# Reordered start-up loads and weight folds, and a rearranged tail of the block loop in a fused conditional-MLP kernel (trn2)

A Trainium2 kernel in Tile, reviewed for correctness before it was run.

## The reference

~~~python
import numpy as np
import jax
import jax.numpy as jnp
def _softmax(x, axis=-1):
    return jax.nn.softmax(x, axis=axis)
def _gelu(x):
    return jax.nn.gelu(x, approximate=True)
def _silu(x):
    return jax.nn.silu(x)
def _sigmoid(x):
    return jax.nn.sigmoid(x)
def _layernorm(x, axis=-1, eps=1e-05):
    m = jnp.mean(x, axis=axis, keepdims=True)
    v = jnp.var(x, axis=axis, keepdims=True)
    return (x - m) / jnp.sqrt(v + eps)
def _scatter_add(tgt, idx, src, axis=0):
    return tgt.at[idx].add(src)
def _segment_sum(src, seg, n):
    return jax.ops.segment_sum(src, seg, n)
kernel_name = 'mk_cond_seq_d1_seqx_r2_a9e13e'
def setup_inputs(seed: int=0):
    np.random.seed(seed)
    _w = jnp.asarray
    def _rec_inputs():
        import jax
        import jax.numpy as jnp
        _rk = jax.random.key(seed)
        x = 7.22e-05 + 1 * jax.random.normal(jax.random.fold_in(_rk, 1), (2, 2048, 512), jnp.float32)
        _lenS = 2048 - jax.random.randint(jax.random.fold_in(_rk, 7), (2,), 0, max(1, 2048 // 4) + 1, jnp.int32)
        _lenS2 = 2048 - jax.random.randint(jax.random.fold_in(_rk, 8), (2,), 0, max(1, 2048 // 4) + 1, jnp.int32)
        cond_1024 = 0.0061147 + 1.02565 * jax.random.normal(jax.random.fold_in(_rk, 11), (2, 512), jnp.float32)
        return (x, cond_1024)
    x, cond_1024 = _rec_inputs()
    def _L0_cond_setup():
        import jax, jax.numpy as jnp
        import numpy as np
        DIM = 512
        FF_MULT = 2
        EPS = 1e-06
        def _ln(x):
            mu = jnp.mean(x, axis=-1, keepdims=True)
            var = jnp.mean(jnp.square(x - mu), axis=-1, keepdims=True)
            return (x - mu) * jax.lax.rsqrt(var + EPS)
        key = jax.random.key(seed)
        ks = jax.random.split(key, 12)
        b, n, d = (4, 1024, DIM)
        h = FF_MULT * d
        s = lambda fan_in: 1.0 / np.sqrt(fan_in)
        return {'x': jax.random.normal(ks[0], (b, n, d), jnp.float32), 't': jax.random.normal(ks[1], (b, d), jnp.float32), 'ada_w': jax.random.normal(ks[2], (d, 6 * d), jnp.float32) * s(d), 'ada_b': jnp.zeros((6 * d,), jnp.float32), 'ssm_w1': jax.random.normal(ks[3], (d, d), jnp.float32) * s(d), 'ssm_b1': jnp.zeros((d,), jnp.float32), 'ssm_w2': jax.random.normal(ks[4], (d, d), jnp.float32) * s(d), 'ssm_b2': jnp.zeros((d,), jnp.float32), 'ff_w1': jax.random.normal(ks[5], (d, h), jnp.float32) * s(d), 'ff_b1': jnp.zeros((h,), jnp.float32), 'ff_w2': jax.random.normal(ks[6], (h, d), jnp.float32) * s(h), 'ff_b2': jnp.zeros((d,), jnp.float32)}
    _L0_cond_all = _L0_cond_setup()
    _L0_cond_in = {k: v for k, v in _L0_cond_all.items() if k in ('ada_w', 'ada_b', 'ssm_w1', 'ssm_b1', 'ssm_w2', 'ssm_b2', 'ff_w1', 'ff_b1', 'ff_w2', 'ff_b2')}
    del _L0_cond_all
    return {'x': x, 'cond_1024': cond_1024, 'L0_cond_ada_w': _L0_cond_in['ada_w'], 'L0_cond_ada_b': _L0_cond_in['ada_b'], 'L0_cond_ssm_w1': _L0_cond_in['ssm_w1'], 'L0_cond_ssm_b1': _L0_cond_in['ssm_b1'], 'L0_cond_ssm_w2': _L0_cond_in['ssm_w2'], 'L0_cond_ssm_b2': _L0_cond_in['ssm_b2'], 'L0_cond_ff_w1': _L0_cond_in['ff_w1'], 'L0_cond_ff_b1': _L0_cond_in['ff_b1'], 'L0_cond_ff_w2': _L0_cond_in['ff_w2'], 'L0_cond_ff_b2': _L0_cond_in['ff_b2']}
def reference(x, cond_1024, L0_cond_ada_w, L0_cond_ada_b, L0_cond_ssm_w1, L0_cond_ssm_b1, L0_cond_ssm_w2, L0_cond_ssm_b2, L0_cond_ff_w1, L0_cond_ff_b1, L0_cond_ff_w2, L0_cond_ff_b2):
    import jax
    import jax.numpy as jnp
    def _L0_cond_ref(x, t, ada_w, ada_b, ssm_w1, ssm_b1, ssm_w2, ssm_b2, ff_w1, ff_b1, ff_w2, ff_b2):
        import jax, jax.numpy as jnp
        import numpy as np
        DIM = 512
        FF_MULT = 2
        EPS = 1e-06
        def _ln(x):
            mu = jnp.mean(x, axis=-1, keepdims=True)
            var = jnp.mean(jnp.square(x - mu), axis=-1, keepdims=True)
            return (x - mu) * jax.lax.rsqrt(var + EPS)
        emb = jnp.dot(jax.nn.silu(t), ada_w) + ada_b
        shift_msa, scale_msa, gate_msa, shift_mlp, scale_mlp, gate_mlp = jnp.split(emb, 6, axis=-1)
        norm = _ln(x) * (1.0 + scale_msa[:, None]) + shift_msa[:, None]
        h = jax.nn.gelu(jnp.dot(norm, ssm_w1) + ssm_b1, approximate=False)
        ssm_out = jnp.dot(h, ssm_w2) + ssm_b2
        x = x + gate_msa[:, None] * ssm_out
        norm2 = _ln(x) * (1.0 + scale_mlp[:, None]) + shift_mlp[:, None]
        hf = jax.nn.gelu(jnp.dot(norm2, ff_w1) + ff_b1, approximate=True)
        ff_out = jnp.dot(hf, ff_w2) + ff_b2
        x = x + gate_mlp[:, None] * ff_out
        return x
    x = _L0_cond_ref(x, cond_1024, L0_cond_ada_w, L0_cond_ada_b, L0_cond_ssm_w1, L0_cond_ssm_b1, L0_cond_ssm_w2, L0_cond_ssm_b2, L0_cond_ff_w1, L0_cond_ff_b1, L0_cond_ff_w2, L0_cond_ff_b2)
    return x
_drawn_inputs = setup_inputs
def setup_inputs(seed=0):
    import zlib
    import numpy as np
    out = dict(_drawn_inputs(seed))
    spreads = {'L0_cond_ada_b': (0.0, 0.1),
     'L0_cond_ssm_b1': (0.0, 0.1),
     'L0_cond_ssm_b2': (0.0, 0.1),
     'L0_cond_ff_b1': (0.0, 0.1),
     'L0_cond_ff_b2': (0.0, 0.1)}
    factors = {}
    for name, (base, spread) in spreads.items():
        noise = np.random.default_rng([zlib.crc32(name.encode()), seed]).standard_normal(out[name].shape)
        drawn = base * np.exp(spread * noise) if base else spread * noise
        out[name] = jnp.asarray(drawn.astype(out[name].dtype))
    for name, factor in factors.items():
        out[name] = (out[name] * factor).astype(out[name].dtype)
    return out
~~~

## The kernel before

This version passed the check below.

~~~python
from contextlib import ExitStack
import concourse.bass as bass
import concourse.tile as tile
from concourse import mybir
from concourse._compat import with_exitstack
from concourse.masks import make_identity
F32 = mybir.dt.float32
AF = mybir.ActivationFunctionType
ALU = mybir.AluOpType
EPS = 1e-06
@with_exitstack
def kernel_body(
    ctx: ExitStack,
    tc: tile.TileContext,
    x: bass.AP,
    cond: bass.AP,
    ada_w: bass.AP,
    ada_b: bass.AP,
    w1: bass.AP,
    b1: bass.AP,
    w2: bass.AP,
    b2: bass.AP,
    fw1: bass.AP,
    fb1: bass.AP,
    fw2: bass.AP,
    fb2: bass.AP,
    out: bass.AP,
):
    nc = tc.nc
    P = 128
    B, N, D = x.shape
    H = fw1.shape[1]
    KD = D // P
    KH = H // P
    C = 4
    TB = C * P
    HT = TB // 2
    NBLK = B * N // TB
    PER_B = N // TB
    NADA = ada_w.shape[1] // D
    const = ctx.enter_context(tc.tile_pool(name="const", bufs=1))
    big = ctx.enter_context(tc.tile_pool(name="big", bufs=8))
    sums = ctx.enter_context(tc.tile_pool(name="sums", bufs=5))
    work = ctx.enter_context(tc.tile_pool(name="work", bufs=1))
    small = ctx.enter_context(tc.tile_pool(name="small", bufs=3))
    ps_t = ctx.enter_context(tc.tile_pool(name="ps_t", bufs=2, space=bass.MemoryType.PSUM))
    ps_g = ctx.enter_context(tc.tile_pool(name="ps_g", bufs=2, space=bass.MemoryType.PSUM))
    ctx.enter_context(tc.manual_schedule())
    x_blk = x.flatten_outer_dims().rearrange("(i p c) d -> i p c d", p=P, c=C)
    out_blk = out.flatten_outer_dims().rearrange("(i p c) d -> i p c d", p=P, c=C)
    G = 32
    IDLE = 6
    R_COND, R_ADA = 0, B * KD
    R_B1 = R_ADA + NADA * KD
    R_FB1 = R_B1 + KD
    ROWS = R_FB1 + KH
    def big_tile(name):
        return big.tile([P, KD, D], F32, tag="big", name=name)
    xs = {}
    def load_x(i, pieces=1):
        xs[i] = big_tile(f"x_{i}")
        for s in range(pieces):
            c = slice(s * C // pieces, (s + 1) * C // pieces)
            nc.sync.dma_start(out=xs[i][:, c, :], in_=x_blk[i][:, c, :])
    ada = {}
    def load_ada(g):
        ada[g] = big_tile(f"ada_{g}")
        nc.sync.dma_start(
            out=ada[g], in_=ada_w[:, g * D : (g + 1) * D].rearrange("(k p) n -> p k n", p=P)
        )
    def load_w(name, w, t=None):
        if t is None:
            t = const.tile([P, w.shape[0] // P, w.shape[1]], F32, tag=name, name=name)
        nc.sync.dma_start(out=t, in_=w.rearrange("(k p) n -> p k n", p=P))
        return t
    def load_row(t, row):
        nc.sync.dma_start(out=t, in_=row.unsqueeze(0).to_broadcast([P, D]))
        return t
    rows = const.tile([ROWS, P], F32, tag="rows", name="rows")
    nc.scalar.dma_start(out=rows[R_COND:R_ADA, :], in_=cond.rearrange("b (k p) -> (b k) p", p=P))
    nc.scalar.dma_start(out=rows[R_ADA:R_B1, :], in_=ada_b.rearrange("(k p) -> k p", p=P))
    nc.scalar.dma_start(out=rows[R_B1:R_FB1, :], in_=b1.rearrange("(k p) -> k p", p=P))
    nc.scalar.dma_start(out=rows[R_FB1:ROWS, :], in_=fb1.rearrange("(k p) -> k p", p=P))
    ident = const.tile([P, P], F32, tag="ident", name="ident")
    make_identity(nc, ident)
    load_x(0, 2)
    load_ada(0)
    load_ada(1)
    w1_sb = load_w("w1", w1)
    load_ada(2)
    brows = big_tile("brows")
    nc.gpsimd.memset(brows[:, :2, :], 0.0)
    for n, g in enumerate((2, 5)):
        nc.scalar.dma_start(
            out=brows[:B, n, :], in_=ada_b[g * D : (g + 1) * D].unsqueeze(0).to_broadcast([B, D])
        )
    w2_sb = load_w("w2", w2)
    load_x(1)
    load_ada(3)
    load_ada(4)
    b2_bc = work.tile([P, D], F32, tag="gb", name="gb2_0", bufs=2)
    load_row(b2_bc, b2)
    fw1_sb = load_w("fw1", fw1)
    def ada_rows(g, bias=None, pa=None):
        if pa is None:
            pa = ps_g.tile([P, D], F32, tag="x", name=f"pada_{g}")
        for k in range(KD):
            nc.tensor.matmul(
                pa[k * G : (k + 1) * G, :],
                silu[:, k, :],
                ada[g][:, k, :],
                start=True,
                stop=True,
                tile_position=(0, k * G),
            )
        t = work.tile([P, D], F32, tag="tmp", name=f"adarows_{g}", bufs=4)
        if bias is None:
            nc.scalar.activation(t, pa, AF.Identity)
        else:
            nc.vector.tensor_tensor(t, pa, bias, ALU.add)
        return t
    mods = {}
    def modulation(g0, part, sums_g):
        m = const.tile([P, KD, B], F32, tag=f"mod_{g0}_{part}", name=f"mod_{g0}_{part}")
        pm = ps_t.tile([P, 512], F32, tag="t", name=f"pmod_{g0}_{part}")
        pv = pm[:, : KD * B].rearrange("p (j b) -> p j b", b=B)
        for n in range(KD):
            nc.tensor.matmul(
                pv[:, n, :], sums_g[:, n * P : (n + 1) * P], pick, start=True, stop=True
            )
        bias = colsT[:, R_ADA + (g0 + part) * KD : R_ADA + (g0 + part + 1) * KD]
        nc.vector.tensor_tensor(m, pv, bias.unsqueeze(2).to_broadcast([P, KD, B]), ALU.add)
        mods[g0, part] = m
    gate = {}
    def gates(g, b, sums_g):
        pg = ps_t.tile([P, D], F32, tag="t", name=f"pgate_{g}_{b}")
        nc.tensor.matmul(pg, pick_bc[:, b, :], sums_g, start=True, stop=True)
        gate[g, b] = pg
        if b:
            gate[g, b] = work.tile([P, D], F32, tag="gate", name=f"gate_{g}_{b}", bufs=2)
            nc.scalar.activation(gate[g, b], pg, AF.Identity)
    def quarters(lo, hi, a, b):
        return {"11": lo[:, :, a], "12": hi[:, :, a], "21": lo[:, :, b], "22": hi[:, :, b]}
    def sums_of_first(q, s, eng):
        return [
            lambda: eng.tensor_tensor(s[1], q["11"], q["21"], ALU.subtract),
            lambda: eng.tensor_tensor(q["21"], q["21"], q["22"], ALU.add),
            lambda: eng.tensor_tensor(s[0], q["21"], q["11"], ALU.subtract),
            lambda: eng.tensor_tensor(s[2], q["12"], s[0], ALU.subtract),
        ]
    def sums_of_second(q, s, eng, last=None):
        last = last or eng
        return [
            lambda: eng.tensor_tensor(s[1], q["22"], q["12"], ALU.subtract),
            lambda: eng.tensor_tensor(q["12"], q["12"], q["11"], ALU.subtract),
            lambda: eng.tensor_tensor(s[0], q["22"], q["12"], ALU.subtract),
            lambda: last.tensor_tensor(s[2], q["21"], s[0], ALU.subtract),
        ]
    def first_operands(q, s):
        return {"P1": q["11"], "P2": q["12"], "P3": s[2], "P4": q["22"], "P5": q["21"], "P6": s[0], "P7": s[1]}
    def second_operands(q, s):
        return {"P1": q["11"], "P2": q["21"], "P3": q["22"], "P4": s[2], "P5": q["12"], "P6": s[0], "P7": s[1]}
    def thirds(t):
        return [t[:, j] for j in range(3)]
    def weight_of_first(name, w_sb):
        K, M = w_sb.shape[1], w_sb.shape[2]
        s = thirds(const.tile([P, 3, K // 2, M // 2], F32, tag=f"{name}_s", name=f"{name}_s"))
        lo, hi = w_sb[:, : K // 2, :], w_sb[:, K // 2 :, :]
        q = quarters(lo, hi, slice(0, M // 2), slice(M // 2, M))
        return first_operands(q, s), sums_of_first(q, s, nc.gpsimd)
    w2_s, fw2_s = [
        const.tile([P, 3, w.shape[0] // P // 2, D // 2], F32, tag=f"{n}_s", name=f"{n}_s")
        for n, w in (("w2", w2), ("fw2", fw2))
    ]
    def weight_of_second(w_sb, s, gt, engs):
        K = w_sb.shape[1]
        def fold(k):
            engs[k % len(engs)].tensor_tensor(w_sb[:, k, :], w_sb[:, k, :], gt, ALU.mult)
        ops = [lambda k=k: fold(k) for k in range(K)]
        lo, hi = w_sb[:, : K // 2, :], w_sb[:, K // 2 :, :]
        q = {
            "11": lo[:, :, : D // 2],
            "12": lo[:, :, D // 2 :],
            "21": hi[:, :, : D // 2],
            "22": hi[:, :, D // 2 :],
        }
        s = thirds(s)
        return second_operands(q, s), ops + sums_of_second(q, s, nc.gpsimd)
    Q = P // C
    ORDER = ("P1", "P2", "P6", "P5", "P7", "P3", "P4")
    BANK = {"P1": "y", "P6": "y", "P7": "y", "P4": "y", "P2": "x", "P5": "v", "P3": "v"}
    def group(name, kdim, lhs, rhs, after, hooks, parted=(), order=ORDER):
        ps = {}
        for p in order:
            b = BANK[p]
            fresh = b not in ps
            if fresh:
                ps[b] = ps_g.tile([P, 2, HT], F32, tag=b, name=f"p{b}_{name}")
            for j in range(2):
                for k in range(kdim):
                    nc.tensor.matmul(
                        ps[b][:, j, :],
                        lhs(p, j, k),
                        rhs(p, j, k),
                        start=(fresh and j == 0 and k == 0),
                        stop=(p in ("P2", "P3", "P4") and k == kdim - 1),
                        skip_group_check=True,
                    )
                if p in parted:
                    after(p, ps, slice(j, j + 1))
            if p not in parted:
                after(p, ps, slice(0, 2))
            for op in hooks.get(p, ()):
                op()
    def hook(hooks, places, ops):
        for n, op in enumerate(ops):
            hooks.setdefault(places[min(n, len(places) - 1)], []).append(op)
    def tmp(name):
        return work.tile([P, 2, HT], F32, tag="tmp", name=name, bufs=4)
    class Norm:
        def __init__(self, i, which):
            self.i, self.which, self.name = i, which, f"{which}_{i}"
            self.xn = {}
        def stats(self):
            n = self.name
            self.mv = small.tile([P, C, nc.vector.BN_AGGR_DIM], F32, tag="mv", name=f"mv{n}")
            def op(c):
                st = small.tile([P, nc.vector.BN_STATS_DIM], F32, tag="st", name=f"st{n}_{c}")
                nc.vector.bn_stats(st, xs[self.i][:, c, :])
                nc.vector.bn_aggr(self.mv[:, c, :], st)
            return [lambda c=c: op(c) for c in range(C)]
        def scales(self):
            n, v = self.name, nc.gpsimd
            ve = small.tile([P, C], F32, tag="ve", name=f"ve{n}")
            v.tensor_scalar(ve, self.mv[:, :, 1], EPS, None, ALU.add)
            r = small.tile([P, C], F32, tag="r", name=f"r{n}")
            v.tensor_tensor(r, ve, minus_half, ALU.pow)
            e = small.tile([P, C], F32, tag="e", name=f"e{n}")
            v.tensor_tensor(e, r, r, ALU.mult)
            v.tensor_tensor(e, e, ve, ALU.mult)
            v.tensor_scalar(e, e, -0.5, 1.5, ALU.mult, ALU.add)
            self.rstd = small.tile([P, C], F32, tag="rstd", name=f"rstd{n}")
            v.tensor_tensor(self.rstd, r, e, ALU.mult)
            self.nmr = small.tile([P, C], F32, tag="nmr", name=f"nmr{n}")
            v.tensor_tensor(self.nmr, self.mv[:, :, 0], self.rstd, ALU.mult)
            v.tensor_scalar(self.nmr, self.nmr, -1.0, None, ALU.mult)
        def blocks(self):
            return work.tile([P, C, KD, C, Q], F32, tag="blocks", name=f"blocks{self.name}")
        def normal(self, c, eng=None, on_pe=False):
            if c == 0:
                self.nT = big_tile(f"nT{self.name}")
                self.xn = self.blocks().rearrange("p m k c q -> p m (k c q)") if on_pe else self.nT
            t = self.xn[:, c, :]
            x_c = xs[self.i][:, c, :]
            if eng is None:
                nc.scalar.activation(
                    t, x_c, AF.Identity, bias=self.nmr[:, c : c + 1], scale=self.rstd[:, c : c + 1]
                )
            else:
                eng.tensor_scalar(
                    t, x_c, self.rstd[:, c : c + 1], self.nmr[:, c : c + 1], ALU.mult, ALU.add
                )
        def turn(self, c):
            if c == 0:
                self.bl = self.blocks()
            nc.vector.transpose(
                self.bl[:, :, :, c, :].rearrange("p m k q -> p k m q"),
                self.nT[:, c, :].rearrange("p (k m q) -> p k m q", k=KD, m=C),
            )
        def move(self):
            for a in range(C):
                for m in range(C):
                    nc.sync.dma_start(
                        out=self.nT[m * Q : (m + 1) * Q, a, :],
                        in_=self.bl[a * Q : (a + 1) * Q, m].rearrange("p k c q -> p (k c q)"),
                    )
        def transpose(self, k, pt=None):
            if pt is None:
                pt = ps_t.tile([P, TB], F32, tag="t", name=f"pt{self.name}_{k}")
            for c in range(C):
                nc.tensor.transpose(
                    pt[:, c * P : (c + 1) * P], self.xn[:, c, k * P : (k + 1) * P], ident
                )
            return pt
        def modulate(self, k, pt=None, eng=None):
            b = self.i // PER_B
            g0 = 0 if self.which == 1 else 3
            shift, scale = [mods[g0, part][:, k, b : b + 1] for part in range(2)]
            dst = self.nT.rearrange("p a (k c q) -> p a k c q", k=KD, c=C)[:, :, k]
            src = dst if pt is None else pt.rearrange("p (c a q) -> p a c q", c=C, a=C)
            if pt is None:
                dst = src = self.nT[:, :, k * P : (k + 1) * P]
            if eng is None:
                nc.scalar.activation(dst, src, AF.Identity, bias=shift, scale=scale)
            else:
                eng.tensor_scalar(dst, src, scale, shift, ALU.mult, ALU.add)
        def turned(self, on_dve=()):
            return [
                lambda k=k: self.modulate(k, self.transpose(k), nc.vector if k in on_dve else None)
                for k in range(KD)
            ]
        def moved(self):
            return [lambda k=k: self.modulate(k) for k in range(KD)]
        def summed(self, eng, last=None):
            s = thirds(sums.tile([P, 3, C, KD // 2, HT // C], F32, tag="s", name=f"nS{self.name}"))
            h = self.nT.rearrange("p a (k h r) -> p a k h r", k=KD, h=2)
            lo, hi = h[:, :, : KD // 2], h[:, :, KD // 2 :]
            q = {
                "11": lo[:, :, :, 0],
                "12": lo[:, :, :, 1],
                "21": hi[:, :, :, 0],
                "22": hi[:, :, :, 1],
            }
            self.ops = second_operands(q, s)
            return sums_of_second(q, s, eng, last)
    def hidden(name, rhs, wops, bT, func, lo, hi, g, hooks, order=ORDER):
        m0 = 2 * g
        half = bT.shape[1] // 2
        tmps = {}
        def bias(r):
            cols = bT[:, r * half + m0 : r * half + m0 + 2]
            return cols.unsqueeze(2).to_broadcast([P, 2, HT])
        def act(dst, src, col):
            nc.scalar.activation(dst[:, m0 : m0 + 2, col * HT : (col + 1) * HT], src, func)
        def after(p, ps, _):
            if p == "P1":
                tmps["s1"] = tmp(f"s1{name}")
                nc.vector.tensor_tensor(tmps["s1"], ps["y"], bias(0), ALU.add)
            elif p == "P2":
                nc.vector.tensor_tensor(tmps["s1"], ps["x"], tmps["s1"], ALU.add)
                act(lo, tmps["s1"], 0)
            elif p == "P6":
                tmps["u2"] = tmp(f"u2{name}")
                nc.vector.tensor_tensor(tmps["u2"], ps["y"], bias(0), ALU.add)
            elif p == "P5":
                tmps["s5"] = tmp(f"s5{name}")
                nc.vector.tensor_tensor(tmps["s5"], ps["v"], bias(1), ALU.add)
            elif p == "P7":
                nc.vector.tensor_tensor(tmps["s5"], ps["y"], tmps["s5"], ALU.add)
                act(hi, tmps["s5"], 1)
            elif p == "P3":
                nc.vector.tensor_tensor(tmps["u2"], ps["v"], tmps["u2"], ALU.add)
                act(lo, tmps["u2"], 1)
            else:
                for j in range(2):
                    nc.scalar.activation(
                        hi[:, m0 + j, :HT], ps["y"][:, j, :], func, bias=bT[:, half + m0 + j : half + m0 + j + 1]
                    )
        group(
            name,
            KD // 2,
            lambda p, j, k: wops[p][:, k, (m0 + j) * P : (m0 + j + 1) * P],
            lambda p, j, k: rhs[p][:, :, k, :].rearrange("p a (c q) -> p c a q", q=Q),
            after,
            hooks,
            order=order,
        )
    def residual(name, i, hops, wops, kdim, hooks, last=False, order=ORDER):
        xt = xs[i]
        F = D // 2
        q = {
            "11": xt[:, 0:2, :F],
            "12": xt[:, 0:2, F:],
            "21": xt[:, 2:4, :F],
            "22": xt[:, 2:4, F:],
        }
        dest = {"P1": "11", "P2": "11", "P6": "12", "P5": "22", "P7": "22", "P3": "12", "P4": "21"}
        def after(p, ps, js):
            d = q[dest[p]][:, js]
            nc.vector.tensor_tensor(d, ps[BANK[p]][:, js], d, ALU.add)
            if last and p == "P7":
                nc.sync.dma_start(out=out_blk[i][:, 2:4, F:], in_=xt[:, 2:4, F:])
            if last and p == "P4":
                s = slice(2 + js.start, 2 + js.stop)
                nc.sync.dma_start(out=out_blk[i][:, s, :F], in_=xt[:, s, :F])
        parted = ("P4",) if last else ()
        group(name, kdim, hops, lambda p, j, k: wops[p][:, k, :], after, hooks, parted, order)
    def biases(i, gb):
        return [
            lambda c=c: nc.gpsimd.tensor_tensor(xs[i][:, c, :], xs[i][:, c, :], gb, ALU.add)
            for c in range(C)
        ]
    def gate_bias(gt, row, name):
        t = work.tile([P, D], F32, tag="gb", name=name, bufs=2)
        load_row(t, row)
        nc.gpsimd.tensor_tensor(t, gt, t, ALU.mult)
        return t
    def store(i, half):
        s = slice(half * C // 2, (half + 1) * C // 2)
        nc.sync.dma_start(out=out_blk[i][:, s, :], in_=xs[i][:, s, :])
    class First:
        def __init__(self, i, rhs, hooks, order=ORDER):
            hA = big_tile(f"hA_{i}")
            self.i, self.lo, self.hi = i, hA[:, : KD // 2, :], hA[:, KD // 2 :, :]
            hidden(f"hA_{i}", rhs, w1_ops, b1T, AF.Gelu, self.lo, self.hi, 0, hooks, order)
        def summed(self, eng):
            s = thirds(sums.tile([P, 3, KD // 2, HT], F32, tag="s", name=f"hSA_{self.i}"))
            q = quarters(self.lo, self.hi, slice(0, HT), slice(HT, TB))
            self.ops = first_operands(q, s)
            return sums_of_first(q, s, eng)
        def __call__(self, p, j, k):
            return self.ops[p][:, k, j * P : (j + 1) * P]
    class Second:
        def __init__(self, i):
            self.i, self.lo, self.hi = i, big_tile(f"hClo_{i}"), big_tile(f"hChi_{i}")
            self.parts = {}
        def group(self, g, rhs, hooks):
            hidden(f"hC_{self.i}_{g}", rhs, fw1_ops, fb1T, AF.Gelu_apprx_tanh, self.lo, self.hi, g, hooks)
        def summed(self, g, eng):
            s = thirds(sums.tile([P, 3, 2, HT], F32, tag="s", name=f"hSC_{self.i}_{g}"))
            r = slice(2 * g, 2 * g + 2)
            q = quarters(self.lo[:, r, :], self.hi[:, r, :], slice(0, HT), slice(HT, TB))
            self.parts[g] = first_operands(q, s)
            return sums_of_first(q, s, eng)
        def __call__(self, p, j, k):
            return self.parts[k // 2][p][:, k % 2, j * P : (j + 1) * P]
    def run(ops):
        for op in ops:
            op()
    EARLY, ALL = ("P1", "P2", "P6", "P5", "P7"), ORDER
    FIRST = ("P1", "P2", "P5", "P6", "P7", "P3", "P4")
    n1 = {0: Norm(0, 1), 1: Norm(1, 1)}
    minus_half = const.tile([P, C], F32, tag="minus_half", name="minus_half")
    nc.gpsimd.memset(minus_half, -0.5)
    silu = const.tile([P, KD, G], F32, tag="silu", name="silu")
    nc.gpsimd.memset(silu, 0.0)
    unread = small.tile([P, C], F32, tag="unread", name="unread", bufs=1)
    nc.scalar.activation(unread, minus_half, AF.Silu)
    colsT = const.tile([P, ROWS], F32, tag="colsT", name="colsT")
    pt = ps_t.tile([P, 512], F32, tag="t", name="rowsT")
    b1T = colsT[:, R_B1:R_FB1]
    fb1T = colsT[:, R_FB1:ROWS]
    idle = ps_g.tile([P, C, P], F32, tag="v", name="idle")
    for n in range(IDLE):
        if n == IDLE - 2:
            nc.tensor.transpose(pt[:, :ROWS], rows, ident[:ROWS, :ROWS])
        nc.tensor.matmul(
            idle, ident, ident.unsqueeze(1).to_broadcast([P, C, P]), start=True, stop=True
        )
    run(n1[0].stats())
    n1[0].scales()
    nc.vector.tensor_copy(colsT, pt[:, :ROWS])
    nc.scalar.activation(
        silu[:, :, :B].rearrange("p k b -> p b k"),
        colsT[:, R_COND:R_ADA].rearrange("p (b k) -> p b k", b=B),
        AF.Silu,
    )
    for g in (1, 4):
        rows_g = colsT[:, R_ADA + g * KD : R_ADA + (g + 1) * KD]
        nc.vector.tensor_scalar(rows_g, rows_g, 1.0, None, ALU.add)
    pick = const.tile([P, B], F32, tag="pick", name="pick")
    nc.vector.tensor_reduce(
        pick,
        ident.rearrange("p (k q) -> p q k", q=G)[:, :B, :],
        axis=mybir.AxisListType.X,
        op=ALU.add,
    )
    pick_bc = const.tile([P, B, P], F32, tag="pick_bc", name="pick_bc")
    nc.vector.tensor_copy(pick_bc, pick.unsqueeze(2).to_broadcast([P, B, P]))
    w1_ops, w1_sums = weight_of_first("w1", w1_sb)
    run(w1_sums)
    rows_0 = ada_rows(0)
    for c in range(C):
        n1[0].normal(c, nc.vector if c % 2 else None, on_pe=True)
    modulation(0, 0, rows_0)
    rows_1 = ada_rows(1)
    pts = {}
    def transposed(k):
        pts[k] = n1[0].transpose(k, ps_g.tile([P, TB], F32, tag="yv"[k % 2], name=f"pt1_0_{k}"))
    transposed(0)
    transposed(1)
    modulation(0, 1, rows_1)
    transposed(2)
    transposed(3)
    for k in range(KD):
        n1[0].modulate(k, pts[k], nc.vector if k % 2 else None)
    run(n1[0].summed(nc.vector))
    load_ada(5)
    fw2_sb = load_w("fw2", fw2)
    gb, hA = {2: b2_bc}, {}
    found = {}
    def ssm_gate():
        for b in range(B):
            gates(2, b, found["rows"])
        found["w2"] = weight_of_second(w2_sb, w2_s, gate[2, 0], (nc.vector,))
        nc.vector.tensor_tensor(b2_bc, gate[2, 0], b2_bc, ALU.mult)
    def fold2(lo, hi):
        return [lambda k=k: found["w2"][1][k]() for k in range(lo, hi)]
    hooks = {}
    hook(hooks, ("P2",), [lambda: found.update(rows=ada_rows(2, brows[:, 0, :]))])
    st = n1[1].stats()
    hook(hooks, ("P5",), st[:1])
    hook(hooks, ("P6",), st[1:2] + [ssm_gate] + fold2(0, 2) + biases(0, b2_bc))
    hook(hooks, ("P7",), fold2(2, 8))
    hook(hooks, ("P3",), st[2:])
    hA[0] = First(0, n1[0].ops, hooks, FIRST)
    w2_ops = found["w2"][0]
    hA_sums = hA[0].summed(nc.vector)
    hooks = {}
    hook(hooks, ("P1",), [n1[1].scales] + hA_sums[:2])
    def conditioning():
        rows_3 = ada_rows(3)
        rows_4 = ada_rows(4, pa=ps_t.tile([P, D], F32, tag="t", name="pada_4"))
        for c in range(C):
            n1[1].normal(c, on_pe=True)
        found.update(shift=rows_3, scale=rows_4)
    hook(hooks, ("P2",), hA_sums[2:] + [conditioning])
    hook(hooks, ("P6",), [lambda: modulation(3, 0, found["shift"]), lambda: modulation(3, 1, found["scale"])])
    hook(hooks, ("P7", "P3", "P4"), n1[1].turned())
    n2 = {0: Norm(0, 2)}
    st = n2[0].stats()
    hook(hooks, ("P3",), st[:2])
    residual("oA_0", 0, hA[0], w2_ops, KD // 2, hooks, order=FIRST)
    fw1_ops, fw1_sums = weight_of_first("fw1", fw1_sb)
    run(fw1_sums)
    run(n1[1].summed(nc.vector))
    hooks = {}
    hook(hooks, ("P1",), st[2:] + [n2[0].scales])
    hook(hooks, ("P2",), [lambda c=c: n2[0].normal(c, on_pe=True) for c in range(C)])
    hook(hooks, ("P2",), biases(1, gb[2]))
    hook(hooks, ("P6",), [lambda: found.update(rows=ada_rows(5, brows[:, 1, :]))])
    hook(hooks, ("P3", "P3", "P4", "P4"), n2[0].turned((1, 3)))
    hA[1] = First(1, n1[1].ops, hooks, FIRST)
    def ff_gate():
        for b in reversed(range(B)):
            gates(5, b, found["rows"])
        found["fw2"] = weight_of_second(fw2_sb, fw2_s, gate[5, 0], (nc.vector,))
    n2_sums = n2[0].summed(nc.vector, nc.gpsimd)
    run(n2_sums[:2])
    fb2_bc = work.tile([P, D], F32, tag="gb", name="gb5_0", bufs=2)
    load_row(fb2_bc, fb2)
    load_x(2)
    gb[5] = fb2_bc
    def fold5(lo, hi):
        return [lambda k=k: found["fw2"][1][k]() for k in range(lo, hi)]
    def gb5_0():
        nc.vector.tensor_tensor(fb2_bc, gate[5, 0], fb2_bc, ALU.mult)
    first_hooks = {}
    hook(first_hooks, ("P1",), [ff_gate])
    hook(first_hooks, ("P1", "P2"), n2_sums[2:])
    hook(first_hooks, ("P6", "P5", "P7", "P3"), fold5(0, 4))
    fold = None
    for i in range(NBLK):
        nxt, nx2, last = i + 1 < NBLK, i + 2 < NBLK, i + 1 == NBLK
        if nx2:
            n1[i + 2] = Norm(i + 2, 1)
        hooks = {} if i else first_hooks
        if nxt:
            hook(hooks, EARLY if i else ("P2",), hA[i + 1].summed(nc.gpsimd))
        if nx2:
            hook(hooks, ("P2", "P3", "P4"), n1[i + 2].stats())
        if fold:
            hook(hooks, ("P5", "P7"), fold[:2])
        hC = Second(i)
        hC.group(0, n2[i].ops, hooks)
        hooks = {}
        if nx2:
            hook(hooks, ("P1",), [n1[i + 2].scales])
            hook(hooks, EARLY, [lambda c=c: n1[i + 2].normal(c) for c in range(C)])
            hook(hooks, ("P7", "P3", "P3", "P4"), [lambda c=c: n1[i + 2].turn(c) for c in range(C)])
            hook(hooks, ("P4",), [n1[i + 2].move])
        hook(hooks, EARLY, hC.summed(0, nc.gpsimd))
        if i == 0:
            hook(hooks, ("P1", "P2", "P6", "P5"), fold5(4, 8))
            hook(hooks, ("P7",), fold5(8, 12) + [gb5_0] + biases(0, gb[5]))
        if fold:
            hook(hooks, EARLY, fold[2:6])
        hC.group(1, n2[i].ops, hooks)
        if i == 0:
            fw2_ops = found["fw2"][0]
        hooks = {}
        hook(hooks, EARLY, hC.summed(1, nc.gpsimd))
        if nxt:
            if nx2:
                hook(hooks, ("P7",), n1[i + 2].moved())
            if fold:
                hook(hooks, EARLY, fold[6:8])
                hook(hooks, ("P7",), fold[8:])
            n2[i + 1] = Norm(i + 1, 2)
            hook(hooks, ("P3", "P4"), n2[i + 1].stats())
            residual(f"oA_{i + 1}", i + 1, hA[i + 1], w2_ops, KD // 2, hooks)
        else:
            for p in EARLY:
                run(hooks.get(p, ()))
        fold = None
        hooks = {}
        if nxt:
            hook(hooks, ("P1",), [n2[i + 1].scales] + [lambda c=c: n2[i + 1].normal(c) for c in range(C)])
            hook(hooks, ("P2", "P2", "P6"), [lambda c=c: n2[i + 1].turn(c) for c in range(C)])
            hook(hooks, ("P6",), [n2[i + 1].move])
        if i + 3 < NBLK:
            hook(hooks, ("P6",), [lambda: load_x(i + 3)])
        refold2 = (i + 2) % PER_B == 0 and nx2
        if refold2:
            hook(hooks, ("P1",), [lambda: load_w("w2", w2, w2_sb)])
        if nx2:
            if refold2:
                gb[2] = gate_bias(gate[2, (i + 2) // PER_B], b2, "gb2_1")
            hook(hooks, ("P1", "P2"), n1[i + 2].summed(nc.gpsimd))
            hook(hooks, ("P2", "P6"), biases(i + 2, gb[2]))
        if nxt:
            hook(hooks, ("P3",), n2[i + 1].moved())
        hook(hooks, ("P3",), [lambda: store(i, 0)])
        residual(f"oC_{i}", i, hC, fw2_ops, KH // 2, hooks, last)
        if not last:
            store(i, 1)
        if nxt:
            run(n2[i + 1].summed(nc.gpsimd))
        refold5 = (i + 1) % PER_B == 0 and nxt
        if refold5:
            load_w("fw2", fw2, fw2_sb)
            gb[5] = gate_bias(gate[5, (i + 1) // PER_B], fb2, "gb5_1")
            fw2_ops, fold = weight_of_second(
                fw2_sb, fw2_s, gate[5, (i + 1) // PER_B], (nc.vector,)
            )
        hooks = {}
        if nxt:
            hook(hooks, EARLY, biases(i + 1, gb[5]))
        if refold2:
            w2_ops, w2_fold = weight_of_second(w2_sb, w2_s, gate[2, (i + 2) // PER_B], (nc.gpsimd,))
            hook(hooks, ALL, w2_fold)
        if nx2:
            hA[i + 2] = First(i + 2, n1[i + 2].ops, hooks)
        else:
            for p in ORDER:
                run(hooks.get(p, ()))
_INS = [
    "x",
    "cond_1024",
    "L0_cond_ada_w",
    "L0_cond_ada_b",
    "L0_cond_ssm_w1",
    "L0_cond_ssm_b1",
    "L0_cond_ssm_w2",
    "L0_cond_ssm_b2",
    "L0_cond_ff_w1",
    "L0_cond_ff_b1",
    "L0_cond_ff_w2",
    "L0_cond_ff_b2",
]
_OUTS = [((2, 2048, 512), "float32")]
def kernel(**inputs):
    import numpy as _np
    import concourse.bacc as _bacc
    import concourse.tile as _tile
    from concourse import mybir as _mybir
    from concourse.bass_utils import run_bass_kernel_spmd as _run
    nc = _bacc.Bacc("TRN2", target_bir_lowering=False, num_devices=1)
    arrays, args = {}, []
    for name in _INS:
        a = _np.ascontiguousarray(inputs[name])
        arrays[f"in_{name}_dram"] = a
        args.append(
            nc.dram_tensor(
                f"in_{name}_dram", a.shape, _mybir.dt.from_np(a.dtype), kind="ExternalInput"
            ).ap()
        )
    for i, (shape, dtype) in enumerate(_OUTS):
        dt = _mybir.dt.from_np(_np.dtype(dtype))
        args.append(nc.dram_tensor(f"out_{i}_dram", shape, dt, kind="ExternalOutput").ap())
    with _tile.TileContext(nc) as tc:
        kernel_body(tc, *args)
    r = _run(nc, [arrays], core_ids=[0])
    got = tuple(r.results[0][f"out_{i}_dram"] for i in range(len(_OUTS)))
    return got[0]
~~~

## The change

The change shortens the start and the tail of the kernel. At the start it drops one warm-up matmul, loads the `b2` row ahead of two conditioning weight slabs, and moves the last `w2` sum off the critical hook. In the loop, the next-to-last block has no further first-norm to prepare, so it runs the next block's SSM residual before its own second feed-forward group. That lets the second norm of the last block be normalised, turned and moved under that group, with its operand sums done on VectorE.

~~~diff
--- before.py
+++ after.py
@@ -48,9 +48,9 @@
     ctx.enter_context(tc.manual_schedule())
     x_blk = x.flatten_outer_dims().rearrange("(i p c) d -> i p c d", p=P, c=C)
     out_blk = out.flatten_outer_dims().rearrange("(i p c) d -> i p c d", p=P, c=C)
     G = 32
-    IDLE = 6
+    IDLE = 5
     R_COND, R_ADA = 0, B * KD
     R_B1 = R_ADA + NADA * KD
     R_FB1 = R_B1 + KD
     ROWS = R_FB1 + KH
@@ -95,12 +95,12 @@
             out=brows[:B, n, :], in_=ada_b[g * D : (g + 1) * D].unsqueeze(0).to_broadcast([B, D])
         )
     w2_sb = load_w("w2", w2)
     load_x(1)
+    b2_bc = work.tile([P, D], F32, tag="gb", name="gb2_0", bufs=2)
+    load_row(b2_bc, b2)
     load_ada(3)
     load_ada(4)
-    b2_bc = work.tile([P, D], F32, tag="gb", name="gb2_0", bufs=2)
-    load_row(b2_bc, b2)
     fw1_sb = load_w("fw1", fw1)
     def ada_rows(g, bias=None, pa=None):
         if pa is None:
             pa = ps_g.tile([P, D], F32, tag="x", name=f"pada_{g}")
@@ -431,9 +431,9 @@
     b1T = colsT[:, R_B1:R_FB1]
     fb1T = colsT[:, R_FB1:ROWS]
     idle = ps_g.tile([P, C, P], F32, tag="v", name="idle")
     for n in range(IDLE):
-        if n == IDLE - 2:
+        if n == IDLE - 1:
             nc.tensor.transpose(pt[:, :ROWS], rows, ident[:ROWS, :ROWS])
         nc.tensor.matmul(
             idle, ident, ident.unsqueeze(1).to_broadcast([P, C, P]), start=True, stop=True
         )
@@ -490,15 +490,15 @@
     hook(hooks, ("P2",), [lambda: found.update(rows=ada_rows(2, brows[:, 0, :]))])
     st = n1[1].stats()
     hook(hooks, ("P5",), st[:1])
     hook(hooks, ("P6",), st[1:2] + [ssm_gate] + fold2(0, 2) + biases(0, b2_bc))
-    hook(hooks, ("P7",), fold2(2, 8))
+    hook(hooks, ("P7",), fold2(2, 7))
     hook(hooks, ("P3",), st[2:])
     hA[0] = First(0, n1[0].ops, hooks, FIRST)
     w2_ops = found["w2"][0]
     hA_sums = hA[0].summed(nc.vector)
     hooks = {}
-    hook(hooks, ("P1",), [n1[1].scales] + hA_sums[:2])
+    hook(hooks, ("P1",), [n1[1].scales] + fold2(7, 8) + hA_sums[:2])
     def conditioning():
         rows_3 = ada_rows(3)
         rows_4 = ada_rows(4, pa=ps_t.tile([P, D], F32, tag="t", name="pada_4"))
         for c in range(C):
@@ -552,43 +552,55 @@
         if fold:
             hook(hooks, ("P5", "P7"), fold[:2])
         hC = Second(i)
         hC.group(0, n2[i].ops, hooks)
-        hooks = {}
-        if nx2:
-            hook(hooks, ("P1",), [n1[i + 2].scales])
-            hook(hooks, EARLY, [lambda c=c: n1[i + 2].normal(c) for c in range(C)])
-            hook(hooks, ("P7", "P3", "P3", "P4"), [lambda c=c: n1[i + 2].turn(c) for c in range(C)])
-            hook(hooks, ("P4",), [n1[i + 2].move])
-        hook(hooks, EARLY, hC.summed(0, nc.gpsimd))
-        if i == 0:
-            hook(hooks, ("P1", "P2", "P6", "P5"), fold5(4, 8))
-            hook(hooks, ("P7",), fold5(8, 12) + [gb5_0] + biases(0, gb[5]))
-        if fold:
-            hook(hooks, EARLY, fold[2:6])
-        hC.group(1, n2[i].ops, hooks)
-        if i == 0:
-            fw2_ops = found["fw2"][0]
-        hooks = {}
-        hook(hooks, EARLY, hC.summed(1, nc.gpsimd))
-        if nxt:
+        def second_group(hooks):
+            if nx2:
+                hook(hooks, ("P1",), [n1[i + 2].scales])
+                hook(hooks, EARLY, [lambda c=c: n1[i + 2].normal(c) for c in range(C)])
+                hook(hooks, ("P7", "P3", "P3", "P4"), [lambda c=c: n1[i + 2].turn(c) for c in range(C)])
+                hook(hooks, ("P4",), [n1[i + 2].move])
+            if i == 0:
+                hook(hooks, ("P1", "P2", "P6", "P5"), fold5(4, 8))
+                hook(hooks, ("P7",), fold5(8, 12) + [gb5_0] + biases(0, gb[5]))
+            if fold:
+                hook(hooks, EARLY, fold[2:6])
+            hC.group(1, n2[i].ops, hooks)
+        def ssm_residual(hooks):
             if nx2:
                 hook(hooks, ("P7",), n1[i + 2].moved())
             if fold:
                 hook(hooks, EARLY, fold[6:8])
                 hook(hooks, ("P7",), fold[8:])
             n2[i + 1] = Norm(i + 1, 2)
             hook(hooks, ("P3", "P4"), n2[i + 1].stats())
             residual(f"oA_{i + 1}", i + 1, hA[i + 1], w2_ops, KD // 2, hooks)
-        else:
+        def norm_2(hooks, turns, then):
+            hook(hooks, ("P1",), [n2[i + 1].scales] + [lambda c=c: n2[i + 1].normal(c) for c in range(C)])
+            hook(hooks, turns, [lambda c=c: n2[i + 1].turn(c) for c in range(C)])
+            hook(hooks, (then,), [n2[i + 1].move])
+        early = nxt and not nx2
+        hooks = {}
+        hook(hooks, EARLY, hC.summed(0, nc.gpsimd))
+        if early:
+            ssm_residual(hooks)
+            hooks = {}
+            norm_2(hooks, ("P6", "P6", "P5", "P7"), "P7")
+        second_group(hooks)
+        if i == 0:
+            fw2_ops = found["fw2"][0]
+        hooks = {}
+        hook(hooks, ("P1", "P1", "P1", "P2") if early else EARLY, hC.summed(1, nc.gpsimd))
+        if nx2:
+            ssm_residual(hooks)
+            hooks = {}
+        elif not nxt:
             for p in EARLY:
                 run(hooks.get(p, ()))
+            hooks = {}
         fold = None
-        hooks = {}
-        if nxt:
-            hook(hooks, ("P1",), [n2[i + 1].scales] + [lambda c=c: n2[i + 1].normal(c) for c in range(C)])
-            hook(hooks, ("P2", "P2", "P6"), [lambda c=c: n2[i + 1].turn(c) for c in range(C)])
-            hook(hooks, ("P6",), [n2[i + 1].move])
+        if nx2:
+            norm_2(hooks, ("P2", "P2", "P6"), "P6")
         if i + 3 < NBLK:
             hook(hooks, ("P6",), [lambda: load_x(i + 3)])
         refold2 = (i + 2) % PER_B == 0 and nx2
         if refold2:
@@ -598,15 +610,15 @@
                 gb[2] = gate_bias(gate[2, (i + 2) // PER_B], b2, "gb2_1")
             hook(hooks, ("P1", "P2"), n1[i + 2].summed(nc.gpsimd))
             hook(hooks, ("P2", "P6"), biases(i + 2, gb[2]))
         if nxt:
-            hook(hooks, ("P3",), n2[i + 1].moved())
+            hook(hooks, ("P5" if early else "P3",), n2[i + 1].moved())
         hook(hooks, ("P3",), [lambda: store(i, 0)])
         residual(f"oC_{i}", i, hC, fw2_ops, KH // 2, hooks, last)
         if not last:
             store(i, 1)
         if nxt:
-            run(n2[i + 1].summed(nc.gpsimd))
+            run(n2[i + 1].summed(nc.vector if early else nc.gpsimd))
         refold5 = (i + 1) % PER_B == 0 and nxt
         if refold5:
             load_w("fw2", fw2, fw2_sb)
             gb[5] = gate_bias(gate[5, (i + 1) // PER_B], fb2, "gb5_1")
~~~

## The check

The check is the build for the chip, then a run in the instruction-level simulator with its race detector on. The run must end, and the outputs must be finite and agree with the reference within bounds. The ways it can end:

A. it passes
B. a data race: two accesses to the same memory (SBUF, PSUM or DRAM) that nothing orders, a PSUM bank conflict among them
C. a semaphore race: a wait that different increments can meet, or an increment or clear that is not ordered with a wait and can change what the wait sees
D. deadlock or hang: instructions wait on each other for ever, whether the build finds the cycle, the simulator stops, or the run times out
E. NaN or inf turns up in an output or on the way
F. wrong values: finite, but they differ from the reference by more than the check allows
G. a read of memory that was never written or still holds another tile's data, or an access out of bounds
H. the build refuses the kernel: no space, an operand or instruction that the hardware rules do not allow, or a check of the builder such as low-precision accumulation
I. the chip stops the program with an error

## The review, before the run

The sizes are `KD=4`, `KH=8`, `C=4`, `NBLK=8`. `early = nxt and not nx2` is true only at `i=6`. Trips 0 to 5 and trip 7 keep their group order, but in trips 0 to 5 `hC.summed(0, ...)` is now hooked ahead of `scales`.

**Trip 6, program order.** The sequence is now `hC.group(0)`, `oA_7`, `hC.group(1)`, `oC_6`.
- `oA_7` needs `hA[7].ops`. `hA[i + 1].summed` is hooked into group 0, which is traced first.
- `n2[7]` is created in `ssm_residual` before `norm_2` names it.
- Its stats run at P3 and P4 of `oA_7`. Rows 0:2 of `xs[7]` are final after P3 and rows 2:4 after P4, so chunk 0 at P3 and chunks 1 to 3 at P4 read finished data.
- Next come `scales` and four `normal` at P1 of group 1, turns at P6, P6, P5 and P7, and `move` at P7. `moved` follows at P5 of `oC_6`, and `summed(nc.vector)` after that. Every read follows its write in the trace.
- `biases(7, gb[5])` changes `xs[7]` only at the end of the trip, after `normal` has read it.

**Doubtful place: `summed(1)` hooked inside the residual that consumes it.**
- The places `("P1","P1","P1","P2")` put `s[1]`, the in-place `q["21"]` and `s[0]` after P1, and `s[2]` after P2.
- `first_operands` gives P1 and P2 the untouched `11` and `12`. P6 reads `s[0]`, P5 the updated `21`, P7 `s[1]`, P3 `s[2]` and P4 the untouched `22`.
- With `ORDER` P1, P2, P6, P5, P7, P3, P4, each operand is written before it is read.
- `parts[1]` is set when `summed(1)` is called, before `residual` indexes `parts[k // 2]`.

**Split of the `w2` fold.** Ops 0 to 3 scale, and ops 4 to 7 form the sums. Op 7 writes `s[2]`, which `second_operands` gives only to P4. It now runs in the P1 hook of `oA_0`, whose P4 comes last. Its inputs `21` and `s[0]` are final by then, and it does not read the PSUM gate tile.

**Slots.**
- `big` (8): trip 6 holds `x_6`, `x_7`, `nT2_6`, `hA_7`, `hClo_6`, `hChi_6`, then `nT2_7`. That is 7.
- `sums` (5): `nS2_6`, `hSA_7`, `hSC_6_0`, `hSC_6_1`, `nS2_7`. That is 5 even if none is released.
- `blocks` (1): `n2[7].turn` follows `n2[6].move` from trip 5, with no user between them.
- PSUM x, y and v (2 each): `hC_6_0`, `oA_7` and `hC_6_1` rotate. The third use waits only on readers from group 0.
- `tmp` (4): three per hidden group, released by activations already queued.
- `gb` (2): moving `gb2_0` ahead of `ada_3` does not change the order within its tag or within `big`.

**Engine cycles in trip 6.** DVE turns wait on ACT `normal`, which waits on Pool `scales`, which waits on DVE stats placed earlier in DVE order. The move DMAs wait on the turns, ACT `modulate` on the moves, and the DVE sums on `modulate`. No edge points back. In trips 0 to 5, Pool's `summed(0)` op ahead of `scales` needs only ACT writes from group 0, which precede `normal` in ACT order.

**Start-up.** With `IDLE = 5` and `n == IDLE - 1`, the transpose into `pt` still runs at n=4, before `colsT` is copied. The `idle` result is never read.

**Fold across trips.** `fold` set at i=3 is consumed at i=4 as `[:2]`, `[2:6]`, `[6:8]` and `[8:]`, all before `fold = None`. The nested functions only read `fold`, and they run in the same trip as their `i`.

**PSUM flags, shapes, numerics.** `group`, `hidden` and `residual` are untouched. The VectorE sums use the same fp32 access patterns that `n1[0].summed(nc.vector)` already uses. Both inputs start at partition 0, so the Trainium skill's VectorE hang rule for inputs in different quadrants does not apply.

**Tail.** At i=7, `summed(0)` goes into group 1 and `summed(1)` is run directly before `oC_7`, as before.

The place deserving least trust is trip 6's new interleaving of `oA_7`, the norm and `summed(1)`. The orderings above close it.

Chances: A 93%, B 1%, C 1%, D 2%, E 0.5%, F 1%, G 0.5%, H 0.5%, I 0.5%.
Forecast: A

## The result

The version passed the check.

## An earlier try

An earlier version of this change read memory that it had not written, or went out of bounds:

~~~text
RuntimeError: Attempt to read data for sbuf tensor hSC_6_1_3156 (id: 369) accessed memory that's potentially conflicting with
  - hSC_5_1_2729 (line 410, id: 328)
~~~

From that version to this one:

~~~diff
--- before.py
+++ after.py
@@ -589,7 +589,7 @@
         if i == 0:
             fw2_ops = found["fw2"][0]
         hooks = {}
-        hook(hooks, EARLY, hC.summed(1, nc.gpsimd))
+        hook(hooks, ("P1", "P1", "P1", "P2") if early else EARLY, hC.summed(1, nc.gpsimd))
         if nx2:
             ssm_residual(hooks)
             hooks = {}
~~~

## Which parts matter

Each of these was run through the same check:

- the change without its part at lines 52 to 52 (from `IDLE = 6`) of the kernel before: passed the check
- the change without its part at lines 99 to 435 (from `load_ada(3)`) of the kernel before: passed the check
- the change without its part at lines 494 to 494 (from `hook(hooks, ("P7",), fold2(2, 8))`) of the kernel before: passed the check

## Why

The doubtful part is trip 6, the only one where `early = nxt and not nx2` is true. It is also the only trip where `hook(hooks, ("P1", "P1", "P1", "P2") if early else EARLY, hC.summed(1, nc.gpsimd))` feeds the hooks of the group that reads those sums.

In trips 0 to 5 the same line fills the hooks of `ssm_residual`. That residual reads `hA[i + 1]`, so the sums are all emitted before `oC_i`. In trip 7 the sums are run directly. In trip 6 `oA_7` has already been traced, so the four operations land inside `oC_6`.

`group` emits a product's matmuls and then runs that product's hooks. `sums_of_first` makes, in order, `s[1]`, the in-place `21`, `s[0]` and `s[2]`. `first_operands` gives `s[0]` to P6, `21` to P5, `s[1]` to P7 and `s[2]` to P3. The order of `oC_6` is P1, P2, P6, P5, P7, P3, P4.

| op | earlier try (`EARLY`) | this version | product that reads it |
|---|---|---|---|
| `s[1]` | after P1 | after P1 | P7 |
| `21` | after P2 | after P1 | P5 |
| `s[0]` | after P6 | after P1 | P6 |
| `s[2]` | after P5 | after P2 | P3 |

Only `s[0]` was late. The tile got its slot when `s[1]` was written, and then P6 read a third that nothing had written. The count of `sums` tiles agrees with the message. From `hSC_5_1` the order is `nS1_7`, `nS2_6`, `hSA_7`, `hSC_6_0`, `hSC_6_1`. That is five tiles later in a pool with `bufs=5`, and the error names exactly `hSC_6_1` and `hSC_5_1`. The difference between the failing and the passing version is this one line, so the early placement decides.

P1, P2 and P4 read `11`, `12` and `22`, which no sum overwrites. The in-place write to `21` therefore does not disturb an earlier product.

The rest of trip 6 keeps write before read.
- The stats of `n2[7]` run at P3 and P4 of `oA_7`: chunk 0 after P3, when rows 0:2 are final, and the others after P4.
- `normal` comes at P1 of group 1, the last `turn` and `move` at P7, and `moved` at P5 of `oC_6`. `summed(nc.vector)` follows the residual.
- A slip such as hooking a `turn` after `move` would have let the DMAs read blocks not yet turned (not run).
- `big` needs at most seven of its eight slots there: `x_6`, `x_7`, `nT2_6`, `hA_7`, `hClo_6`, `hChi_6`, `nT2_7`.

The split `w2` fold holds for the same kind of reason. Operation 7 writes `s[2]`, and `second_operands` gives it only to P4. It now runs after P1 of `oA_0`, whose P4 is last. Placed after P4, it would repeat the fault of the earlier try (not run).

Three runs left out start-up parts: `IDLE = 6` restored, the load and transpose placement restored, and `fold2(2, 8)` restored. All passed, so none of these parts is needed for correctness. If only line 494 was put back, operation 7 ran twice. It rewrites `s[2]` from `21` and `s[0]`, which stay unchanged in between, so a pass is expected.

No run left out the loop rearrangement alone or varied the other hook places of trip 6. Their safety rests on reading the code and on the passing runs, all of which kept them.

## On a chip

The pass does not show whether the rearranged tail is faster on a chip. All of `n2[7].summed` now runs on VectorE with two SBUF inputs, and the Trainium skill's SBUF page says such instructions contend with GpSimd instructions that read SBUF. No chip run is shown.

## The review in hindsight

The forecast of A was right. The deciding step was the section on "`summed(1)` hooked inside the residual that consumes it". It placed each of the four operations after a product, matched each product to its operand through `first_operands`, and found every write ahead of its read. That is exactly the order which the earlier try broke, with `s[0]` hooked at P6 while P6 read it. The review also saw that trip 6 is the only trip with this arrangement, and named the interleaving as the place of least trust.

Its checks of the `w2` split, the stats at P3 and P4 and the start-up transpose agree with the passing runs. No real flaw shows. One addition would have sharpened it: trying the old places `EARLY` on the same table would have shown why the new tuple is needed.

## What to carry to other kernels

When a group of operations is moved so that its hooks run inside the group that consumes their results, lay each hook's place beside the first step that reads its output. A hook that runs after step P6 cannot supply P6. Places that were safe when the hooks rode on an unrelated group must be worked out again, and in the one trip that takes the new path. A tile that is partly written takes a slot all the same, so an unwritten part can hold an earlier tile's bytes.
